# A change to a kernel

A Trainium2 kernel in Tile. Each change is traced through the code before it is run; then its result is given, and at the end why.

## The inputs

From the reference program:

~~~python
kernel_name = 'mk_adj_resnorm_d2_adj_128_e95858'
def setup_inputs(seed: int = 0):
    np.random.seed(seed)
    _w = jnp.asarray
    def _rec_inputs():
        import jax
        import jax.numpy as jnp
        _gk = jax.random.key(seed)
        x = -0.000929 + 1 * jax.random.normal(jax.random.fold_in(_gk, 1), (3327, 128), jnp.float32)
        _w = (1.0 + jnp.arange(3327, dtype=jnp.float32)) ** -0.5
        _w = _w / _w.mean()
        _pij = jnp.clip(0.00480914 * _w[:, None] * _w[None, :], 0.0, 1.0)
        _a = jax.random.uniform(jax.random.fold_in(_gk, 2), (3327, 3327)) < _pij
        _a = jnp.logical_or(_a, jnp.eye(3327, dtype=bool))
        _af = _a.astype(jnp.float32)
        adj = _af
        return x, adj
    x, adj = _rec_inputs()
    def _L0_gnn_setup():
        import jax, jax.numpy as jnp
        import numpy as np
        N = 8192
        D = 128
        EDGE_P = 0.005
        key = jax.random.key(seed)
        kx, ka, kb = jax.random.split(key, 3)
        x = jax.random.normal(kx, (N, D), dtype=jnp.float32)
        adj = (jax.random.uniform(ka, (N, N)) < EDGE_P).astype(jnp.float32)
        adj = jnp.maximum(adj, jnp.eye(N, dtype=jnp.float32))
        beta = jax.random.uniform(kb, (1,), dtype=jnp.float32)
        return {'x': x, 'adj': adj, 'beta': beta}
    _L0_gnn_all = _L0_gnn_setup()
    _L0_gnn_in = {k: v for k, v in _L0_gnn_all.items() if k in ('beta', )}
    del _L0_gnn_all
    def _L1_gnn_setup():
        import jax, jax.numpy as jnp
        import numpy as np
        N = 1024
        D = 128
        H = 8
        key = jax.random.key(seed)
        ks = jax.random.split(key, 7)
        s = (D * H) ** (-0.5)
        return {'x': jax.random.normal(ks[0], (N, D), dtype=jnp.float32), 'spatial_encoding': jax.random.normal(ks[1], (N, N), dtype=jnp.float32), 'edge_encoding': jax.random.normal(ks[2], (N, N), dtype=jnp.float32), 'Wq': jax.random.normal(ks[3], (D * H, D), dtype=jnp.float32) * s, 'Wk': jax.random.normal(ks[4], (D * H, D), dtype=jnp.float32) * s, 'Wv': jax.random.normal(ks[5], (D * H, D), dtype=jnp.float32) * s, 'Wo': jax.random.normal(ks[6], (D, D * H), dtype=jnp.float32) * s}
    _L1_gnn_all = _L1_gnn_setup()
    _L1_gnn_in = {k: v for k, v in _L1_gnn_all.items() if k in ('Wq', 'Wk', 'Wv', 'Wo', )}
    del _L1_gnn_all
    return {
        "x": x,
        "adj": adj,
        "L0_gnn_beta": _L0_gnn_in["beta"],
        "L1_gnn_Wq": _L1_gnn_in["Wq"],
        "L1_gnn_Wk": _L1_gnn_in["Wk"],
        "L1_gnn_Wv": _L1_gnn_in["Wv"],
        "L1_gnn_Wo": _L1_gnn_in["Wo"],
    }
~~~

## The kernel

This version passes the check below.

~~~python
import math
from contextlib import ExitStack
import concourse.bass as bass
import concourse.tile as tile
from concourse import mybir
from concourse.bass import ds
from concourse.masks import make_identity
from concourse._compat import with_exitstack
F32 = mybir.dt.float32
F32R = mybir.dt.float32r
BF16 = mybir.dt.bfloat16
AF = mybir.ActivationFunctionType
ALU = mybir.AluOpType
AX = mybir.AxisListType
PSUM = bass.MemoryType.PSUM
DRAM = bass.MemoryType.DRAM
P = 128
N = 3327
T = 26
NP = P * T
D = 128
H = 8
C = D * H
HG = P // H
NG = D // HG
QT = 3
NB = (T + QT - 1) // QT
G4 = D // 4
KR = 4 * H
W = 416
PC = 2 * W
NPC = NP // PC
PAD = -1.0e20
BIG = 3.0e38
EPS = 1e-5
FULL = ((0, 112), (112, P - 1))
@with_exitstack
def gnn_two_layers(
    ctx: ExitStack,
    tc: tile.TileContext,
    x: bass.AP,
    adj: bass.AP,
    beta: bass.AP,
    wqT: bass.AP,
    wkT: bass.AP,
    wvT: bass.AP,
    woT: bass.AP,
    out: bass.AP,
):
    nc = tc.nc
    const = ctx.enter_context(tc.tile_pool(name="const", bufs=1))
    dram = ctx.enter_context(tc.tile_pool(name="dram", bufs=1, space=DRAM))
    small = ctx.enter_context(tc.tile_pool(name="small", bufs=4))
    ident = const.tile([P, P], F32, name="ident")
    make_identity(nc, ident)
    two = const.tile([P, P], BF16, name="two")
    nc.vector.tensor_scalar_mul(two, ident, 2.0)
    real = const.tile([P, 1], F32, name="real")
    nc.vector.tensor_scalar(real, ident[:, P - 1 : P], -1.0, 1.0, op0=ALU.mult, op1=ALU.add)
    q_s = dram.tile([NP, C], F32, name="q_s")
    k_s = dram.tile([NP, C], F32, name="k_s")
    v_s = dram.tile([NP, C], F32, name="v_s")
    o_s = dram.tile([NP, C], F32, name="o_s")
    qp_s = dram.tile([D, H, 2, NP], F32, name="qp_s")
    kp_s = dram.tile([D, H, 2, NP], F32, name="kp_s")
    vt_s = dram.tile([G4, P, 4, T, H + 1], F32, name="vt_s")
    aT_s = dram.tile([T, P, T, P], BF16, name="aT_s")
    x1_s = dram.tile([T, P, D], F32, name="x1_s")
    def node_rows(a: bass.AP, t: int, width: int, parts: int = P, first: int = 0):
        return bass.AP(
            tensor=a.tensor,
            offset=a.offset + (first * T + t) * width,
            ap=[[T * width, parts], [1, width]],
        )
    def node_parts():
        return [(slice(a, b), T * D) for a, b in FULL] + [(slice(P - 1, P), (T - 1) * D)]
    def node_blocks(a: bass.AP, part: slice, width: int):
        return bass.AP(
            tensor=a.tensor,
            offset=a.offset + part.start * T * D,
            ap=[[T * D, part.stop - part.start], [1, width]],
        )
    def heads(a: bass.AP):
        return bass.AP(
            tensor=a.tensor,
            offset=a.offset,
            ap=[[HG * N * H, NG], [T * H, P], [N * H, HG], [1, T * H]],
        )
    def load_adj(pool, t: int):
        raw = pool.tile([P, NP], F32, name="raw")
        nc.gpsimd.memset(raw[:, N:NP], PAD)
        if t < T - 1:
            nc.sync.dma_start(raw[:, :N], node_rows(adj, t, N))
        else:
            for a, b in FULL:
                nc.sync.dma_start(raw[a:b, :N], node_rows(adj, t, N, b - a, a))
            nc.sync.dma_start(raw[P - 1 : P, :N], node_rows(adj, t - 1, N, 1, P - 1))
        return raw
    def every(a: bass.AP, t: int):
        return a.rearrange("r (p t) -> r t p", t=T)[:, t, :]
    def layernorm(dst: bass.AP, src: bass.AP):
        stats = small.tile([P, T, nc.vector.BN_STATS_DIM], F32, name="ln_stats", bufs=1)
        mv = small.tile([P, T, nc.vector.BN_AGGR_DIM], F32, name="ln_mv", bufs=1)
        rstd = small.tile([P, T], F32, name="ln_rstd", bufs=1)
        for t in range(T):
            nc.vector.bn_stats(stats[:, t, :], src[:, t, :])
            nc.vector.bn_aggr(mv[:, t, :], stats[:, t, :])
        nc.vector.tensor_scalar(rstd, mv[:, :, 1], EPS, None, op0=ALU.add)
        nc.scalar.activation(rstd, rstd, AF.Sqrt)
        nc.vector.reciprocal(rstd, rstd)
        for t in range(T):
            nc.vector.tensor_scalar(
                dst[:, t, :],
                src[:, t, :],
                mv[:, t, 0:1],
                rstd[:, t : t + 1],
                op0=ALU.subtract,
                op1=ALU.mult,
            )
    def copy(i: int, dst: bass.AP, src: bass.AP):
        if i % 2:
            nc.scalar.copy(dst, src)
        else:
            nc.vector.tensor_copy(dst, src)
    def piece(a: bass.AP, j: int):
        return a[:, j * PC : (j + 1) * PC].rearrange("p (a b) -> p a b", a=2)
    def turn(ps, block, c: int):
        n = min(4, T - 4 * c)
        tp = ps.tile([P, 4, P], F32, name="tp")
        for i in range(n):
            nc.tensor.transpose(tp[:, i, :], block(4 * c + i), ident)
        return tp[:, :n, :], 4 * c, 4 * c + n
    NCH = (T + 3) // 4
    with ExitStack() as l0:
        big = l0.enter_context(tc.tile_pool(name="l0_big", bufs=1))
        adj_raw = l0.enter_context(tc.tile_pool(name="adj_raw", bufs=3))
        work = l0.enter_context(tc.tile_pool(name="l0_work", bufs=2))
        one_n = l0.enter_context(tc.tile_pool(name="l0_n", bufs=1))
        ptp = l0.enter_context(tc.tile_pool(name="l0_pt", bufs=2))
        ps_sc = l0.enter_context(tc.tile_pool(name="l0_sc", bufs=2, space=PSUM))
        ps_tp = l0.enter_context(tc.tile_pool(name="l0_tp", bufs=2, space=PSUM))
        ps_x = l0.enter_context(tc.tile_pool(name="l0_x", bufs=1, space=PSUM))
        def score_piece(lhsT, rhs, j):
            sc = ps_sc.tile([P, 2, 512], F32, name="sc")
            for i in range(2):
                c = j * PC + i * W
                nc.tensor.matmul(sc[:, i, :W], lhsT, rhs[:, c : c + W], start=True, stop=True)
            return sc[:, :, :W]
        class Tile0:
            pass
        tiles = [Tile0() for _ in range(T)]
        half = NP // 2
        def load(t: int):
            u = tiles[t]
            u.raw = load_adj(adj_raw, t)
            u.xr = ptp.tile([P, D], F32, name="xr", bufs=5)
            if t < T - 1:
                nc.sync.dma_start(u.xr, node_rows(x, t, D))
            else:
                nc.gpsimd.memset(u.xr, 0.0)
                nc.sync.dma_start(u.xr[: P - 1], node_rows(x, t, D, P - 1))
        def adj_chunk(t: int, c: int):
            u = tiles[t]
            if c == 0:
                u.aT = ptp.tile([P, T, P], BF16, name="aT", bufs=1)
            tp, a, b = turn(ps_tp, lambda k: every(u.raw, k), c)
            nc.scalar.copy(u.aT[:, a:b, :], tp)
            if c == NCH - 1:
                nc.sync.dma_start(aT_s[t], u.aT)
        def mask(t: int):
            u = tiles[t]
            nc.scalar.activation(u.raw, u.raw, AF.Identity, bias=minus, scale=1.0e9)
        def inverse_log(t: int):
            u = tiles[t]
            u.y = work.tile([P, NP], F32, name="y")
            nc.scalar.activation(u.y, norm_k, AF.Ln, bias=norm_c[:, t : t + 1])
        def part_of(i: int):
            return slice(i * half, (i + 1) * half)
        def inverse_exp(t: int, i: int):
            y = tiles[t].y[:, part_of(i)]
            nc.scalar.activation(y, y, AF.Exp, scale=-1.0)
        def inverse_product(t: int, i: int):
            u = tiles[t]
            if i == 0:
                u.n = one_n.tile([P, NP], F32, name="n")
            h = part_of(i)
            nc.vector.scalar_tensor_tensor(
                u.n[:, h], norm_k[:, h], norm_c[:, t : t + 1], u.y[:, h], op0=ALU.add, op1=ALU.mult
            )
        def inverse_newton(t: int, i: int):
            u = tiles[t]
            y = u.y[:, part_of(i)]
            nc.vector.scalar_tensor_tensor(
                y, u.n[:, part_of(i)], -2.0, y, op0=ALU.add, op1=ALU.mult
            )
        def scores(t: int, j: int):
            u = tiles[t]
            if j == 0:
                u.s = work.tile([P, NP], F32, name="s")
                u.mn = small.tile([P, NPC], F32, name="mn")
            sc = score_piece(every(xT, t), xT, j)
            nc.vector.scalar_tensor_tensor(
                piece(u.s, j), sc, by_q[:, t : t + 1], piece(u.y, j), op0=ALU.mult, op1=ALU.mult
            )
            nc.vector.tensor_tensor_reduce(
                out=piece(u.s, j),
                in0=piece(u.s, j),
                in1=piece(u.raw, j),
                scale=-1.0,
                scalar=BIG if j == 0 else u.mn[:, j - 1 : j],
                op0=ALU.add,
                op1=ALU.min,
                accum_out=u.mn[:, j : j + 1],
            )
        def weights(t: int, i: int):
            u = tiles[t]
            if i == 0:
                u.den = small.tile([P, 2], F32, name="den0")
            part = u.s[:, part_of(i)]
            nc.scalar.activation(
                part, part, AF.Exp, bias=u.mn[:, NPC - 1 : NPC], scale=-1.0,
                accum_out=u.den[:, i : i + 1],
            )
        def turn_weights(t: int, c: int):
            u = tiles[t]
            if c == 0:
                u.pts = {}
            tp, a, b = turn(ps_tp, lambda k: u.s[:, k * P : (k + 1) * P], c)
            u.pts[c] = ptp.tile([P, 4, P], F32, name="pt")[:, : b - a, :], a, b
            if c in (3, 5):
                nc.scalar.copy(u.pts[c][0], tp)
            else:
                nc.vector.tensor_copy(u.pts[c][0], tp)
        def weigh0(t: int, c: int):
            u = tiles[t]
            if c == 0:
                u.acc = ps_x.tile([P, 512], F32, name="acc0")[:, :D]
            pt, a, b = u.pts.pop(c)
            for k in range(a, b):
                nc.tensor.matmul(
                    u.acc, pt[:, k - a, :], xn[:, k, :], start=(k == 0), stop=(k == T - 1)
                )
        def norm_begin(t: int):
            u = tiles[t]
            rden = small.tile([P, 1], F32, name="rden0")
            nc.vector.tensor_reduce(rden, u.den, axis=AX.X, op=ALU.add)
            nc.vector.reciprocal(rden, rden)
            u.hid = small.tile([P, D], F32, name="hid")
            nc.vector.scalar_tensor_tensor(u.hid, u.acc, rden, u.xr, op0=ALU.mult, op1=ALU.add)
            stats = small.tile([P, nc.vector.BN_STATS_DIM], F32, name="stats0")
            u.mv = small.tile([P, nc.vector.BN_AGGR_DIM], F32, name="mv0")
            nc.vector.bn_stats(stats, u.hid)
            nc.vector.bn_aggr(u.mv, stats)
            u.var = small.tile([P, 1], F32, name="var0")
            nc.vector.tensor_scalar(u.var, u.mv[:, 1:2], EPS, None, op0=ALU.add)
        def norm_root(t: int):
            u = tiles[t]
            u.r = small.tile([P, 1], F32, name="r0")
            nc.scalar.activation(u.r, u.var, AF.Ln)
            nc.scalar.activation(u.r, u.r, AF.Exp, scale=-0.5)
        def norm_end(t: int):
            u = tiles[t]
            w = small.tile([P, 1], F32, name="w0")
            nc.vector.tensor_mul(w, u.r, u.r)
            nc.vector.tensor_mul(w, w, u.var)
            nc.vector.tensor_scalar(w, w, -0.5, 1.5, op0=ALU.mult, op1=ALU.add)
            nc.vector.tensor_mul(u.r, u.r, w)
            u.x1 = ptp.tile([P, D], F32, name="x1")
            nc.vector.tensor_scalar(
                u.x1, u.hid, u.mv[:, 0:1], u.r, op0=ALU.subtract, op1=ALU.mult
            )
            nc.sync.dma_start(x1_s[t], u.x1)
        def project_turn(t: int):
            u = tiles[t]
            tp = ps_x.tile([P, 512], F32, name="pq")
            nc.tensor.transpose(tp[:, :P], u.x1, ident)
            u.x1T = ptp.tile([P, P], F32, name="x1T")
            nc.scalar.copy(u.x1T, tp[:, :P])
        def project(t: int, k: int):
            u = tiles[t]
            n, i = divmod(k, 2)
            if i == 0:
                u.row = ptp.tile([P, C], F32, name="row")
            cols = slice(i * 512, (i + 1) * 512)
            pq = ps_x.tile([P, 512], F32, name="pq")
            nc.tensor.matmul(pq, u.x1T, ws[n][:, cols], start=True, stop=True)
            nc.scalar.activation(
                u.row[:, cols], pq, AF.Copy, scale=float(D) ** -0.5 if n == 0 else 1.0
            )
            if i == 1:
                nc.sync.dma_start(node_rows((q_s, k_s, v_s)[n], t, C), u.row)
        with tc.manual_schedule(
            engines={
                mybir.EngineType.PE,
                mybir.EngineType.Activation,
                mybir.EngineType.DVE,
                mybir.EngineType.Pool,
            }
        ):
            xn = big.tile([P, T, D], F32, name="xn")
            nc.gpsimd.memset(xn[:, T - 1, :], 0.0)
            w = (T - 1) * P
            nc.sync.dma_start(xn[:, : T - 1, :], x[:w].rearrange("(t p) d -> p t d", p=P))
            nc.sync.dma_start(xn[: N - w, T - 1, :], x[w:])
            xs = work.tile([P, T, D], F32, name="s")
            nc.gpsimd.memset(xs[:, T - 1, :], 0.0)
            xf = xs.rearrange("p t d -> p (t d)")
            for part, width in node_parts():
                nc.sync.dma_start(xf[part, :width], node_blocks(x, part, width))
            nbeta = const.tile([P, 1], F32, name="nbeta")
            nc.sync.dma_start(
                nbeta, bass.AP(tensor=beta.tensor, offset=beta.offset, ap=[[0, P], [1, 1]])
            )
            ones = const.tile([P, P], F32, name="ones")
            nc.gpsimd.memset(ones, 1.0)
            minus = const.tile([P, 1], F32, name="minus")
            nc.gpsimd.memset(minus, -1.0e9)
            for t in range(3):
                load(t)
            ws = []
            for name, wT in (("wq", wqT), ("wk", wkT), ("wv", wvT)):
                wt = big.tile([P, C], F32, name=name)
                nc.sync.dma_start(wt, wT)
                ws.append(wt)
            nc.gpsimd.tensor_mul(xs, xs, xs)
            norm_q = const.tile([P, T], F32, name="norm_q")
            nc.vector.reduce_sum(norm_q, xs, axis=AX.X)
            nc.scalar.activation(norm_q, norm_q, AF.Sqrt)
            nc.vector.tensor_scalar_max(norm_q, norm_q, 1e-20)
            by_q = const.tile([P, T], F32, name="by_q")
            nc.vector.reciprocal(by_q, norm_q)
            norm_c = const.tile([P, T], F32, name="norm_c")
            nc.vector.tensor_scalar_mul(norm_c, by_q, 1e-7)
            nc.vector.tensor_scalar(by_q, by_q, nbeta, -1.0, op0=ALU.mult, op1=ALU.mult)
            xT = big.tile([P, NP], F32, name="xT")
            sqT = work.tile([P, NP], F32, name="s")
            for c in range(NCH):
                tp, a, b = turn(ps_tp, lambda t: xn[:, t, :], c)
                cols = slice(a * P, b * P)
                tp = tp.rearrange("p t k -> p (t k)")
                copy(c, xT[:, cols], tp)
                nc.gpsimd.tensor_mul(sqT[:, cols], xT[:, cols], xT[:, cols])
            norm_k = big.tile([P, NP], F32, name="norm_k")
            for j in range(NPC):
                nc.scalar.activation(piece(norm_k, j), score_piece(ones, sqT, j), AF.Sqrt)
            nc.scalar.preload_act_table_set("natural_log_exp_and_others")
            for t in range(-2, T + 3):
                def there(n: int):
                    return 0 <= n < T
                for k in range(8):
                    if k == 0 and there(t - 3):
                        project(t - 3, 5)
                    if k == 0 and there(t - 2):
                        norm_begin(t - 2)
                    if k == 0 and there(t - 1):
                        weights(t - 1, 0)
                        weights(t - 1, 1)
                    if k == 0 and there(t - 2):
                        norm_root(t - 2)
                    if there(t):
                        for i in {0: (0, 1), 2: (2,), 4: (3,)}.get(k, ()):
                            scores(t, i)
                    if k == 0 and there(t + 1):
                        inverse_log(t + 1)
                        inverse_exp(t + 1, 0)
                        inverse_exp(t + 1, 1)
                        mask(t + 1)
                    if k == 1 and there(t - 2):
                        norm_end(t - 2)
                    if k > 0 and there(t - 1):
                        turn_weights(t - 1, k - 1)
                        if k > 1:
                            weigh0(t - 1, k - 2)
                    if k == 3 and there(t - 2):
                        project_turn(t - 2)
                    if there(t + 1):
                        for step, i in {
                            3: ((inverse_product, 0),),
                            4: ((inverse_newton, 0),),
                            5: ((inverse_product, 1),),
                            6: ((inverse_newton, 1),),
                        }.get(k, ()):
                            step(t + 1, i)
                    if there(t + 2):
                        for i in {4: (0, 1), 5: (2, 3), 6: (4, 5), 7: (6,)}.get(k, ()):
                            adj_chunk(t + 2, i)
                    if k == 5 and there(t + 3) and t >= 0:
                        load(t + 3)
                    if k > 2 and there(t - 2):
                        project(t - 2, k - 3)
                if there(t - 1):
                    weigh0(t - 1, NCH - 1)
    with ExitStack() as at:
        keys = at.enter_context(tc.tile_pool(name="at_k", bufs=3))
        fix = at.enter_context(tc.tile_pool(name="at_fix", bufs=1))
        sm = at.enter_context(tc.tile_pool(name="at_sm", bufs=2))
        ps_m = at.enter_context(tc.tile_pool(name="at_m", bufs=1, space=PSUM))
        QB = QT * P
        AHEAD, LAG = 7, 2
        parts = []
        for i in range(2):
            three = sm.tile([P, QT, 4, 32], BF16, name=f"parts{i}", bufs=1)
            nc.vector.memset(three, 0.0)
            parts.append(three)
        aT = fix.tile([P, T, QB], BF16, name="aT1")
        eT = fix.tile([P, T, QB], F32, name="eT1")
        units = [(b, g) for b in range(NB) for g in range(G4)]
        NU = len(units)
        def width(b):
            return min(QT, T - b * QT) * P
        def load_adj_tile(b, j):
            w = width(b)
            nc.sync.dma_start(
                aT[:, j, :w].rearrange("p (q n) -> p q n", n=P),
                aT_s[b * QT : b * QT + w // P, :, j].rearrange("q p n -> p q n"),
            )
        def exp_adj_tile(b, j):
            w = width(b)
            nc.scalar.activation(eT[:, j, :w], aT[:, j, :w], AF.Exp, scale=2.0)
        class Unit:
            pass
        def load_unit(i):
            b, g = units[i]
            u = Unit()
            u.i, u.b, u.g = i, b, g
            u.nq = width(b)
            u.nt = u.nq // P
            u.kx = keys.tile([P, NP], F32R, name="kx")
            u.qx = keys.tile([P, QB], F32R, name="qx")
            kx, qx = u.kx.bitcast(F32), u.qx.bitcast(F32)
            for c in range(2):
                nc.sync.dma_start(
                    kx.rearrange("(y c) n -> c y n", c=2)[c],
                    kp_s[4 * g : 4 * g + 4].rearrange("d f r n -> (d f r) n"),
                )
                for r in range(2):
                    nc.sync.dma_start(
                        qx.rearrange("(y r c) n -> r c y n", r=2, c=2)[r, c, :, : u.nq],
                        qp_s[4 * g : 4 * g + 4, :, c, b * QB : b * QB + u.nq].rearrange(
                            "d f n -> (d f) n"
                        ),
                    )
            u.vt = keys.tile([P, 4, T, H + 1], F32, name="vt")
            nc.sync.dma_start(u.vt, vt_s[g])
            if g % 2 == 0:
                load_unit.mx = sm.tile([P, 2, 4, QT, 7], F32, name="mx")
            u.mx_both = load_unit.mx
            u.mx = u.mx_both[:, g % 2]
            u.cx = sm.tile([P, QB], BF16, name="cx")
            return u
        def rows(a):
            return slice(32 * a, 32 * a + KR)
        def max_steps(u, w):
            if width(units[u][0]) == 2 * P:
                full = [((q,), c) for q in range(2) for c in range(6)] + [((0, 1), 6)]
                pairs = [x for v in (u, w) for k in full for x in ((v, (2, 3), *k), None)]
                ones = [(v, (a,), *k) for v in (u, w) for k in full for a in range(2)]
                return list(zip(pairs, ones))
            full = [((q,), c) for q in range(3) for c in range(6)]
            left = ((0, 1), 6)
            def one(v, hs, ks):
                return [(v, (a,), *k) for k in ks for a in hs]
            lo, hi = (0, 1), (2, 3)
            pairs = [(u, lo, *k) for k in full[:12]] + [(u, lo, (2,), 6)]
            ones = one(u, hi, full[13:] + [left]) + one(u, lo, full[12:] + [left])
            pairs += [(u, hi, *k) for k in full[:13]] + [(u, hi, (2,), 6)]
            pairs += [(w, hi, *k) for k in full[:12]]
            ones += one(w, lo, full[13:] + [left])
            pairs += [(w, lo, *k) for k in full[:13]]
            ones += one(w, hi, full[12:] + [left])
            assert len(pairs) == len(ones) == 2 * T
            return list(zip(pairs, ones))
        def max_product(u, dst, a, q, c):
            k0, k1 = (c * 512, c * 512 + 512) if c < 6 else (3072, NP)
            nc.tensor.matmul(
                dst,
                u.qx[rows(a), q * P : (q + 1) * P],
                u.kx[rows(a), k0:k1],
                start=True,
                stop=True,
            )
        def max_pair(i, hs, qs, c):
            u = us[i]
            m = ps_m.tile([P, 2, 512], F32, name="m2")
            h = slice(hs[0], hs[1] + 1)
            if c < 6:
                for k, a in enumerate(hs):
                    max_product(u, m[:, k], a, qs[0], c)
                nc.vector.tensor_reduce(u.mx[:, h, qs[0], c], m, axis=AX.X, op=ALU.max)
                return
            if len(qs) == 2:
                parts_of, dst = [(u, q) for q in qs], u.mx[:, h, qs[0] : qs[1] + 1, c]
            else:
                both = (u, us[i + 1])
                parts_of = [(v, qs[0]) for v in both]
                dst = u.mx_both[:, :, h, qs[0], c].rearrange("p v h -> p h v")
            for x, (v, q) in enumerate(parts_of):
                for k, a in enumerate(hs):
                    max_product(v, m[:, k, x * 256 : (x + 1) * 256], a, q, c)
            nc.vector.tensor_reduce(
                dst, m.rearrange("p a (x k) -> p a x k", x=2), axis=AX.X, op=ALU.max
            )
        def max_single(i, hs, qs, c):
            u = us[i]
            m = ps_m.tile([P, 512], F32, name="m1")
            a = hs[0]
            if c < 6:
                max_product(u, m, a, qs[0], c)
                nc.vector.tensor_reduce(u.mx[:, a, qs[0], c : c + 1], m, axis=AX.X, op=ALU.max)
            else:
                for i, q in enumerate(qs):
                    max_product(u, m[:, i * 256 : (i + 1) * 256], a, q, c)
                nc.vector.tensor_reduce(
                    u.mx[:, a, qs[0] : qs[1] + 1, c],
                    m.rearrange("p (q k) -> p q k", q=2),
                    axis=AX.X,
                    op=ALU.max,
                )
        def shift_parts(u):
            neg = sm.tile([P, 4, QT], F32, name="neg")
            nc.vector.tensor_reduce(
                neg[:, :, : u.nt], u.mx[:, :, : u.nt], axis=AX.X, op=ALU.max, negate=True
            )
            neg = neg[:, :, : u.nt]
            t = parts[u.i % 2].rearrange("p q h x -> p h q x")[:, :, : u.nt]
            rest = sm.tile([P, 4, QT], F32, name="rest")
            rest = rest[:, :, : u.nt]
            nc.gpsimd.tensor_copy(t[:, :, :, 0], neg)
            nc.gpsimd.tensor_tensor(rest, neg, t[:, :, :, 0], ALU.subtract)
            nc.gpsimd.tensor_copy(t[:, :, :, 1], rest)
            nc.gpsimd.tensor_tensor(t[:, :, :, 2], rest, t[:, :, :, 1], ALU.subtract)
        def shift_turn(u, q, dst, start):
            for h in range(4):
                r = slice(32 * h, 32 * h + 32)
                nc.tensor.matmul(
                    dst[r],
                    parts[u.i % 2][:, q, h],
                    unit,
                    start=start,
                    stop=True,
                    tile_position=(0, 32 * h),
                    skip_group_check=True,
                )
        def add_adj(e, u, j):
            for c in range(4):
                r = slice(32 * c, 32 * c + 32)
                nc.tensor.matmul(
                    e[r, : u.nq],
                    two[:, r],
                    aT[:, j, : u.nq],
                    start=False,
                    stop=True,
                    tile_position=(0, 32 * c),
                    skip_group_check=True,
                )
        def shifts(u, es, hs):
            for e, a in zip(es, hs):
                r = slice(32 * a, 32 * a + 3)
                nc.tensor.matmul(
                    e[:, : u.nq], one[r], u.cx[r, : u.nq], start=True, stop=False, skip_group_check=True
                )
        def scores(u, j, es, hs, stop):
            for e, a in zip(es, hs):
                nc.tensor.matmul(
                    e[:, : u.nq],
                    u.kx[rows(a), j * P : (j + 1) * P],
                    u.qx[rows(a), : u.nq],
                    start=False,
                    stop=stop,
                    skip_group_check=True,
                )
        def weigh(u, j, pts):
            for h in range(4):
                nc.tensor.matmul(
                    acc[32 * h : 32 * h + H + 1, : u.nq],
                    u.vt[:, h, j],
                    pts[h // 2][:, h % 2, : u.nq],
                    start=(j == 0),
                    stop=(j == T - 1),
                    tile_position=(0, 32 * h),
                )
        def take(u):
            u.ot = sm.tile([P, QB], F32, name="ot")
            nc.scalar.copy(u.ot[:, : u.nq], acc[:, : u.nq])
        def values_turn(u, dst, start):
            for q in range(u.nt):
                for c in range(4):
                    k = q * P + 32 * c
                    nc.tensor.matmul(
                        dst[32 * c : 32 * c + 32, 36 * q : 36 * q + 36],
                        u.ot[:, k : k + 32],
                        nine.rearrange("p h r -> p (h r)"),
                        start=start,
                        stop=True,
                        tile_position=(0, 32 * c),
                        skip_group_check=True,
                    )
        def finish(u, src):
            of = sm.tile([P, QT, 4, H + 1], F32, name="of")
            nc.scalar.copy(of[:, : u.nt].rearrange("p q h r -> p (q h r)"), src[:, : 36 * u.nt])
            by = of.rearrange("p q h r -> p h q r")[:, :, : u.nt]
            ob = sm.tile([P, 4, QT, H], F32, name="ob")
            rec = sm.tile([P, 4, QT], F32, name="rec")
            nc.vector.reciprocal(rec[:, :, : u.nt], by[:, :, :, H])
            nc.gpsimd.tensor_tensor(
                ob[:, :, : u.nt],
                by[:, :, :, :H],
                rec[:, :, : u.nt].unsqueeze(3).to_broadcast([P, 4, u.nt, H]),
                ALU.mult,
            )
            dst = bass.AP(
                tensor=o_s.tensor,
                offset=o_s.offset + 4 * u.g * N * H + u.b * QT * H,
                ap=[[T * H, P], [N * H, 4], [1, u.nt * H]],
            )
            src = ob.rearrange("p h q f -> p h (q f)")
            if u.b < NB - 1:
                nc.sync.dma_start(dst, src)
            else:
                for a, b in FULL:
                    nc.sync.dma_start(dst[a:b], src[a:b, :, : u.nt * H])
                w = (u.nt - 1) * H
                nc.sync.dma_start(dst[P - 1 : P, :, :w], src[P - 1 : P, :, :w])
        with tc.manual_schedule(
            engines={
                mybir.EngineType.PE,
                mybir.EngineType.Activation,
                mybir.EngineType.DVE,
                mybir.EngineType.Pool,
            }
        ):
            us = {}
            steps = {}
            def max_step(k):
                i, j = divmod(k, 2 * T)
                if 2 * i >= NU:
                    return None
                if j == 0:
                    steps[i] = max_steps(2 * i, 2 * i + 1)
                return steps[i][j]
            def first_max(k):
                pair, single = max_step(k)
                max_pair(*pair)
                max_single(*single)
                if k == T:
                    shift_parts(us[0])
            with ExitStack() as pr:
                work = pr.enter_context(tc.tile_pool(name="pr_work", bufs=2))
                ps_tp = pr.enter_context(tc.tile_pool(name="pr_tp", bufs=4, space=PSUM))
                def prepare(g, src, dst):
                    nat = work.tile([P, HG, T * H], F32, name="nat")
                    nc.sync.dma_start(nat, heads(src)[g])
                    by_t = work.tile([P, T, P], F32, name="by_t", bufs=1)
                    nc.gpsimd.tensor_copy(
                        by_t.rearrange("p t (g h) -> p g t h", h=H),
                        nat.rearrange("p g (t h) -> p g t h", h=H),
                    )
                    for c in range(NCH):
                        tp, a, b = turn(ps_tp, lambda t: by_t[:, t], c)
                        tp = tp.rearrange("p t k -> p (t k)")
                        cols = slice(a * P, b * P)
                        n = (b - a) * P
                        high = work.tile([P, 512], F32R, name="high", bufs=4)[:, :n]
                        low = work.tile([P, 512], F32R, name="low", bufs=4)[:, :n]
                        nc.scalar.copy(high, tp)
                        nc.vector.tensor_sub(low, tp, high.bitcast(F32))
                        for i, part in enumerate((high, low)):
                            if b == T:
                                nc.vector.tensor_copy(
                                    part[:, n - 1 : n], part[:, n - 1 - P : n - P].bitcast(F32)
                                )
                            nc.sync.dma_start(
                                dst[g * HG : (g + 1) * HG, :, i, cols].rearrange(
                                    "d f n -> (d f) n"
                                ),
                                part.bitcast(F32),
                            )
                def prepare_values(g):
                    nat = work.tile([P, HG, T * H], F32, name="nat")
                    nc.sync.dma_start(nat, heads(v_s)[g])
                    for q in range(HG // 4):
                        vals = work.tile([P, 4, T, H + 1], F32, name="vals")
                        nc.gpsimd.memset(vals[:, :, :, H : H + 1], 1.0)
                        nc.gpsimd.tensor_copy(
                            vals[:, :, :, :H],
                            nat[:, 4 * q : 4 * q + 4].rearrange("p g (t h) -> p g t h", h=H),
                        )
                        nc.vector.tensor_scalar_mul(vals[:, :, T - 1], vals[:, :, T - 1], real)
                        nc.sync.dma_start(vt_s[4 * g + q], vals)
                k = 0
                for g in range(NG):
                    for src, dst in ((k_s, kp_s), (q_s, qp_s)):
                        prepare(g, src, dst)
                        for _ in range(3 if g > 1 else 0):
                            if k < T + AHEAD:
                                first_max(k)
                                k += 1
                    prepare_values(g)
                    if g == 0:
                        us[0], us[1] = load_unit(0), load_unit(1)
                        for j in range(T):
                            load_adj_tile(0, j)
                    if 0 < g < 5:
                        for j in range(7 * (g - 1), min(7 * g, T)):
                            exp_adj_tile(0, j)
                while k < T + AHEAD:
                    first_max(k)
                    k += 1
            pp = at.enter_context(tc.tile_pool(name="at_p", bufs=4))
            ps_a = at.enter_context(tc.tile_pool(name="at_a", bufs=2, space=PSUM))
            ps_b = at.enter_context(tc.tile_pool(name="at_b", bufs=1, space=PSUM))
            ps_o = at.enter_context(tc.tile_pool(name="at_o", bufs=1, space=PSUM))
            acc = ps_o.tile([P, 512], F32, name="acc")
            nc.vector.memset(acc, 0.0)
            one = fix.tile([P, P], BF16, name="one")
            nc.vector.tensor_copy(one, ones)
            unit = fix.tile([P, P], BF16, name="unit")
            nc.vector.tensor_copy(unit, ident)
            nine = fix.tile([P, 4, H + 1], F32, name="nine")
            nc.vector.tensor_copy(
                nine, ident.rearrange("p (h x) -> p h x", h=4)[:, :, : H + 1]
            )
            def new_a():
                return [ps_a.tile([P, 512], F32, name="ea") for _ in range(2)]
            e = ps_b.tile([P, 2, 512], F32, name="eb")
            for q in range(QT):
                shift_turn(us[0], q, e[:, 0, q * P : (q + 1) * P], True)
            nc.scalar.copy(us[0].cx, e[:, 0, :QB])
            todo = []
            turn = []
            done = None
            for s in range(NU * T + LAG):
                i, j = divmod(s, T)
                u = us.get(i)
                if u is not None:
                    if j == 2 and i + 2 < NU:
                        us[i + 2] = load_unit(i + 2)
                    k = s + T + AHEAD
                    pair, single = max_step(k) or (None, None)
                    early = pair is not None and pair[1] == (0, 1)
                    e_b = ps_b.tile([P, 2, 512], F32, name="eb")
                    b01 = [e_b[:, x] for x in range(2)]
                    shifts(u, b01, (2, 3))
                    if early:
                        max_pair(*pair)
                    elif single is not None:
                        max_single(*single)
                    scores(u, j, b01, (2, 3), True)
                    pt_b = pp.tile([P, 2, QB], F32, name="pb")
                    nc.scalar.activation(pt_b[:, :, : u.nq], e_b[:, :, : u.nq], AF.Exp)
                    nc.gpsimd.tensor_tensor(
                        pt_b[:, :, : u.nq],
                        pt_b[:, :, : u.nq],
                        eT[:, j, : u.nq].unsqueeze(1).to_broadcast([P, 2, u.nq]),
                        ALU.mult,
                    )
                    e_a = new_a()
                    if early:
                        max_single(*single)
                    elif pair is not None:
                        max_pair(*pair)
                    shifts(u, e_a, (0, 1))
                    scores(u, j, e_a, (0, 1), False)
                    free = e_a[0][:, QB:]
                    x = us.get(i + 1)
                    copies = []
                    q = j - (T - 4)
                    if x is not None and 0 <= q < x.nt:
                        shift_turn(x, q, free, False)
                        copies.append(
                            lambda: nc.scalar.copy(x.cx[:, q * P : (q + 1) * P], free)
                        )
                    if j == T - 6 and done is not None:
                        values_turn(done, free, False)
                        copies.append(lambda: finish(done, free))
                    pt_a = pp.tile([P, 2, QB], F32, name="pa")
                    for h, e in enumerate(e_a):
                        add_adj(e, u, j)
                    for h, e in enumerate(e_a):
                        nc.scalar.activation(pt_a[:, h, : u.nq], e[:, : u.nq], AF.Exp)
                    for f in copies:
                        f()
                    todo.append((u, j, (pt_a, pt_b)))
                    if k % (2 * T) in (T, 2 * T - 1):
                        v = us.get(k // (2 * T) * 2 + (k % (2 * T) > T))
                        if v is not None:
                            shift_parts(v)
                if s >= LAG:
                    w = todo.pop(0)
                    weigh(*w)
                    if w[1] == T - 1:
                        take(w[0])
                        done = us.pop(w[0].i)
                if turn and turn[0][0] <= s:
                    exp_adj_tile(*turn.pop(0)[1:])
                if u is not None and i + 1 < NU and units[i + 1][0] != u.b:
                    load_adj_tile(u.b + 1, j)
                    turn.append((s + 5, u.b + 1, j))
            e = ps_b.tile([P, 2, 512], F32, name="eb")
            values_turn(done, e[:, 0], True)
            finish(done, e[:, 0])
    with ExitStack() as fi:
        big = fi.enter_context(tc.tile_pool(name="fi_big", bufs=1))
        work = fi.enter_context(tc.tile_pool(name="fi_work", bufs=3))
        ps = fi.enter_context(tc.tile_pool(name="fi_ps", bufs=2, space=PSUM))
        ps_tp = fi.enter_context(tc.tile_pool(name="fi_tp", bufs=2, space=PSUM))
        wo = big.tile([P, H, D], F32, name="wo")
        nc.sync.dma_start(wo, woT.rearrange("(m p) c -> p m c", p=P))
        hid = big.tile([P, T, D], F32, name="hid1")
        for t in range(T):
            row = work.tile([P, C], F32, name="orow")
            if t < T - 1:
                nc.sync.dma_start(row, node_rows(o_s, t, C))
            else:
                for a, b in FULL:
                    nc.sync.dma_start(row[a:b], node_rows(o_s, t, C, b - a, a))
                nc.sync.dma_start(row[P - 1 : P], node_rows(o_s, t - 1, C, 1, P - 1))
            x1 = work.tile([P, D], F32, name="x1r")
            nc.sync.dma_start(x1, x1_s[t])
            oT = work.tile([P, H, P], F32, name="oT")
            for half_i in range(2):
                tp = ps_tp.tile([P, 4, P], F32, name="otp")
                for i in range(4):
                    m = 4 * half_i + i
                    nc.tensor.transpose(tp[:, i, :], row[:, m * P : (m + 1) * P], ident)
                copy(half_i, oT[:, 4 * half_i : 4 * half_i + 4, :], tp)
            pp = ps.tile([P, D], F32, name="pp")
            for m in range(H):
                nc.tensor.matmul(pp, oT[:, m, :], wo[:, m, :], start=(m == 0), stop=(m == H - 1))
            nc.vector.tensor_add(hid[:, t, :], pp, x1)
        res = big.tile([P, T, D], F32, name="res")
        layernorm(res, hid)
        rf = res.rearrange("p t d -> p (t d)")
        for part, width in node_parts():
            nc.sync.dma_start(node_blocks(out, part, width), rf[part, :width])
_OUT = ((N, D), "float32")
def kernel(x, adj, L0_gnn_beta, L1_gnn_Wq, L1_gnn_Wk, L1_gnn_Wv, L1_gnn_Wo):
    import numpy as np
    import concourse.bacc as bacc
    from concourse.bass_utils import run_bass_kernel_spmd
    given = {
        "x": x,
        "adj": adj,
        "beta": L0_gnn_beta,
        "wqT": np.asarray(L1_gnn_Wq).T,
        "wkT": np.asarray(L1_gnn_Wk).T,
        "wvT": np.asarray(L1_gnn_Wv).T,
        "woT": np.asarray(L1_gnn_Wo).T,
    }
    nc = bacc.Bacc("TRN2", target_bir_lowering=False, num_devices=1)
    arrays, args = {}, []
    for name, a in given.items():
        a = np.ascontiguousarray(a)
        arrays[f"in_{name}_dram"] = a
        args.append(
            nc.dram_tensor(
                f"in_{name}_dram", a.shape, mybir.dt.from_np(a.dtype), kind="ExternalInput"
            ).ap()
        )
    shape, dtype = _OUT
    args.append(
        nc.dram_tensor("out_0_dram", shape, mybir.dt.from_np(np.dtype(dtype)), kind="ExternalOutput").ap()
    )
    with tile.TileContext(nc) as tc:
        gnn_two_layers(tc, *args)
    r = run_bass_kernel_spmd(nc, [arrays], core_ids=[0])
    return r.results[0]["out_0_dram"]
~~~

## The check

Each version is built for the chip and then run in the instruction-level simulator with its race detector on. The run must end, and the outputs must be finite and agree with the reference within bounds. A version can fail by a data race, a semaphore race, a deadlock, NaN or inf, wrong values, a read of memory that it has not written, or a refusal by the build. The simulator fills memory that was never written with NaN and refuses most reads of bytes that still belong to an earlier tile. Tile gives a tile its slot at its first write; tiles of one tag take their slots in the order in which the code first writes them, while other ready work may be reordered; a deadlock over slots is found when the kernel is built. The race detector takes semaphore waits and drains, with what follows from them, as order. Queue order serves between TensorE's matmuls and transposes, except in the row-tile case below; on another engine it does not order a compute instruction's write after an earlier compute instruction's read, whatever the distance. It also counts as data races, when nothing orders them, two engines on one PSUM bank and 32-partition quadrant, reads included; two matmuls from different row tiles of one tiling mode into one bank and quadrant; and two Pool instructions in which different Q7 cores both read or both write the same 16 partitions, the cores being counted from each operand's start partition. A wait on an engine's compute instruction covers its earlier compute instructions. Most reads of SBUF or PSUM bytes last written under another tensor's name are refused, padding included.

## Change 1, to the kernel above

~~~diff
--- before.py
+++ after.py
@@ -55,6 +55,8 @@
     make_identity(nc, ident)
     two = const.tile([P, P], BF16, name="two")
     nc.vector.tensor_scalar_mul(two, ident, 2.0)
+    unit = const.tile([P, P], BF16, name="unit")
+    nc.vector.tensor_copy(unit, ident)
     real = const.tile([P, 1], F32, name="real")
     nc.vector.tensor_scalar(real, ident[:, P - 1 : P], -1.0, 1.0, op0=ALU.mult, op1=ALU.add)
     q_s = dram.tile([NP, C], F32, name="q_s")
@@ -86,16 +88,14 @@
             offset=a.offset,
             ap=[[HG * N * H, NG], [T * H, P], [N * H, HG], [1, T * H]],
         )
-    def load_adj(pool, t: int):
-        raw = pool.tile([P, NP], F32, name="raw")
+    def load_adj(raw, engine, t: int):
         nc.gpsimd.memset(raw[:, N:NP], PAD)
         if t < T - 1:
-            nc.sync.dma_start(raw[:, :N], node_rows(adj, t, N))
+            engine.dma_start(raw[:, :N], node_rows(adj, t, N))
         else:
             for a, b in FULL:
-                nc.sync.dma_start(raw[a:b, :N], node_rows(adj, t, N, b - a, a))
-            nc.sync.dma_start(raw[P - 1 : P, :N], node_rows(adj, t - 1, N, 1, P - 1))
-        return raw
+                engine.dma_start(raw[a:b, :N], node_rows(adj, t, N, b - a, a))
+            engine.dma_start(raw[P - 1 : P, :N], node_rows(adj, t - 1, N, 1, P - 1))
     def every(a: bass.AP, t: int):
         return a.rearrange("r (p t) -> r t p", t=T)[:, t, :]
     def layernorm(dst: bass.AP, src: bass.AP):
@@ -152,7 +152,10 @@
         half = NP // 2
         def load(t: int):
             u = tiles[t]
-            u.raw = load_adj(adj_raw, t)
+            u.raw = adj_raw.tile([P, NP], F32, name="raw")
+            load_adj(u.raw, nc.sync, t)
+            u.bits = adj_raw.tile([P, NP], BF16, name="bits", bufs=2)
+            load_adj(u.bits, nc.gpsimd, t)
             u.xr = ptp.tile([P, D], F32, name="xr", bufs=5)
             if t < T - 1:
                 nc.sync.dma_start(u.xr, node_rows(x, t, D))
@@ -163,8 +166,11 @@
             u = tiles[t]
             if c == 0:
                 u.aT = ptp.tile([P, T, P], BF16, name="aT", bufs=1)
-            tp, a, b = turn(ps_tp, lambda k: every(u.raw, k), c)
-            nc.scalar.copy(u.aT[:, a:b, :], tp)
+            a, b = 4 * c, min(4 * c + 4, T)
+            tp = ps_tp.tile([P, 4, P], F32, name="tp")
+            for k in range(a, b):
+                nc.tensor.matmul(tp[:, k - a], every(u.bits, k), unit, start=True, stop=True)
+            nc.scalar.copy(u.aT[:, a:b, :], tp[:, : b - a])
             if c == NCH - 1:
                 nc.sync.dma_start(aT_s[t], u.aT)
         def mask(t: int):
@@ -714,8 +720,6 @@
             nc.vector.memset(acc, 0.0)
             one = fix.tile([P, P], BF16, name="one")
             nc.vector.tensor_copy(one, ones)
-            unit = fix.tile([P, P], BF16, name="unit")
-            nc.vector.tensor_copy(unit, ident)
             nine = fix.tile([P, 4, H + 1], F32, name="nine")
             nc.vector.tensor_copy(
                 nine, ident.rearrange("p (h x) -> p h x", h=4)[:, :, : H + 1]
@@ -755,11 +759,11 @@
                         ALU.mult,
                     )
                     e_a = new_a()
+                    shifts(u, e_a, (0, 1))
                     if early:
                         max_single(*single)
                     elif pair is not None:
                         max_pair(*pair)
-                    shifts(u, e_a, (0, 1))
                     scores(u, j, e_a, (0, 1), False)
                     free = e_a[0][:, QB:]
                     x = us.get(i + 1)
~~~

### Trace

1. The diff, hunk by hunk.
   - Top of the body: `unit`, a BF16 [128,128] identity, is now written into pool `const` by `nc.vector.tensor_copy(unit, ident)`.
   - `load_adj` takes a destination and an issuing engine. The memset of columns 3327:3328 stays on Pool, and the copies go to `engine`.
   - `load` fills `u.raw` (tag `raw`, 3 slots) through `nc.sync`, then `u.bits` (tag `bits`, BF16 [128,3328], `bufs=2`) through `nc.gpsimd`.
   - `adj_chunk` replaces the fp32 transposes of `u.raw` with matmuls of `u.bits` by `unit` into `tp`.
   - The later `unit` in pool `fix` is removed.
   - In the attention loop, `shifts(u, e_a, (0, 1))` moves ahead of the max products.

2. Is `unit` written before each read? `make_identity(nc, ident)` fills `ident` and the DVE copy follows. The readers are `adj_chunk` and, much later, `shift_turn`. Both see the same Python name, because the nested functions close over the outer variable. `const` is never closed before them. Values 0 and 1 are exact in BF16. This closes on the new `tensor_copy` line.

3. Is the casting DMA legal? The source `adj` is fp32 and the destination is BF16. The Trainium skill's DMA page ties a cast to SWDGE, that is, to a DMA issued from GpSimd. `load_adj(u.bits, nc.gpsimd, t)` is that form. `node_rows(adj, t, N)` gives [128, 3327], as does `raw[:, :N]`. For t = 25 the rows go 0:112, 112:127 and then 127 from t−1 = 24, so all partitions are written. The memset fills column 3327. PAD −1e20 is within BF16's range.

4. Are the new matmuls right? `every(u.bits, k)` is [128,128] with a step of 26 elements. The stationary operand is BF16 and the moving `unit` is BF16, so the types match. The result is `bits.T @ I`, which equals the transpose. PAD times 0 is 0, with no inf. Adjacency 0/1 is exact.

   `tp` is [128,4,128] F32, or 2048 bytes, one bank. Each of the four matmuls has `start=True` on its own 128 columns. A later start clears bits but not data, and none of them accumulates. For c = 6, a = 24 and b = 26, so two matmuls run and the copy reads `tp[:, :2]`. The values close as correct.

5. Space in the first stage, per partition.
   - `l0_big`: xn 13312 + three weights 12288 + xT 13312 + norm_k 13312 = 52224.
   - `adj_raw`: 3 × 13312 = 39936, plus the new 2 × 6656 = 13312.
   - `l0_work`: 4 × 13312 = 53248. `l0_n`: 13312.
   - `l0_pt`: xr 2560, aT 6656, pt 4096, x1 1024, x1T 1024, row 8192, together 23552.
   - The sum is 195584. `const` and `small` add about 6 KB, giving roughly 201.7 KB against about 212,800 bytes. More than 5 KiB remains, so space closes.

6. Slots of `bits` in the prologue. `for t in range(3): load(t)` runs inside `tc.manual_schedule`, whose engines include Pool and PE.
   - load(0): Pool memset of bits0, slot 0, then its Pool DMA.
   - load(1): Pool memset of bits1, slot 1, then its DMA.
   - load(2): Pool memset of bits2 is its first write and needs a slot. With `bufs=2` it must wait until bits0 is released.
   
   The tag `raw` has 3 slots, so raw0, raw1 and raw2 do not wait. What releases bits0? Its only readers are the matmuls of `adj_chunk(0, c)`. These are written in the main loop at t = −2, under `if there(t + 2)`, for k = 4 to 7. The last is `adj_chunk(0, 6)` at k = 7.

7. Can PE reach `adj_chunk(0, 6)` while Pool waits? In code order PE has, after the loads:
   - seven `turn` calls on `xn`;
   - four `score_piece(ones, sqT, j)` calls, each with two matmuls that read `sqT`;
   - only then the loop with `adj_chunk(0, ...)`.
   
   `sqT` is written by `nc.gpsimd.tensor_mul(sqT[:, cols], xT[:, cols], xT[:, cols])`, a Pool instruction. It stands after load(2)'s memset, as does `nc.gpsimd.tensor_mul(xs, xs, xs)`.

8. The cycle is therefore as follows.
   - Pool: memset of bits2 waits for the release of bits0.
   - Release of bits0 waits for PE's `adj_chunk(0, 6)`.
   - PE stands at `score_piece(ones, sqT, 0)`, which waits for `sqT`.
   - `sqT` waits for Pool, which stands at the memset of bits2.
   
   Is there a way round by reordering? Ready work may be reordered in general, but Pool and PE are both named in `engines=` of the manual schedule. That points to their instructions keeping code order. The hand-interleaved k steps of the loop make sense only on that reading. The definition of `manual_schedule` is not printed, so this part is inferred. A second dependency follows the same path: `by_q`, `norm_c` and `norm_k` all sit behind Pool's products.

9. Would the steady state work? load(t+3) at k = 5 with t = 0 loads bits3, which needs the slot of bits1. Its readers `adj_chunk(1, ...)` ran at t = −1, before t = 0. For t = 22, load(25) needs the slot of bits23, whose readers ran at t = 21. The loop closes, so only the third prologue load is short of a slot.

10. The moved `shifts`. `e_a` takes two `ea` slots, released by the preceding step's `Exp` into `pt_a` and by `copies`, all on Activation. Those wait on scores and `add_adj` of the earlier step, which PE has already passed. They do not wait on this step's max products.

    `shifts` writes the two `ea` banks with `start=True`, and the max products write `m1` or `m2`, different banks. `scores` still follows with `start=False` onto bits that `shifts` set. Head 0 and head 1 use different banks, so no two row tiles share one. This hunk closes.

11. Weighing. Values, dtypes, space and the attention reorder hold up. The fault is three `load` calls ahead of the loop against two `bits` slots. The waiting memset sits on Pool in front of the `sqT` products that PE needs before it can free bits0. Under per-engine code order this cycle holds on every schedule and would be met while the kernel is built. The remaining doubt is whether Pool's order is really fixed. The forecast is a deadlock.

Verdict before the run: it deadlocks (chance of passing: 8 in 100).

### Result

The version deadlocked.

~~~text
DeadlockException: Deadlock detected!
Tile tp_180 (needed by I-181, InstMatmult from kernel.py::131) is waiting for a slot of tag 'tp' (without tag= or offset=, a tile's tag is its name) of pool 'l0_tp' (bufs=2); all of that tag's slots are held by tp_166, tp_173.
Tile bits_143 (needed by I-144, InstMemset from kernel.py::92) is waiting for a slot of tag 'bits' (without tag= or offset=, a tile's tag is its name) of pool 'adj_raw' (bufs=2); all of that tag's slots are held by bits_127, bits_135.
Tile raw_381 (needed by I-383, InstDMACopy from kernel.py::94) is waiting for a slot of tag 'raw' (without tag= or offset=, a tile's tag is its name) of pool 'adj_raw' (bufs=3); all of that tag's slots are held by raw_124, raw_132, raw_140.
Tile xr_717 (needed by I-718, InstDMACopy from kernel.py::161) is waiting for a slot of tag 'xr' (without tag= or offset=, a tile's tag is its name) of pool 'l0_pt' (bufs=5); all of that tag's slots are held by xr_130, xr_138, xr_146, xr_387, xr_524.
If the tiles on a line above must be live at the same time, raise bufs= for their tag or give some of them another tag.
  line 868, in kernel: with tile.TileContext(nc) as tc:
~~~

## Trying a fix

Steps 6 to 8 found this fault: bits_143, load(2)'s tile, waits while bits_127 and bits_135 hold both slots. PE stops earlier than step 8 says, at tp_180; raw_381 and xr_717 follow. A repair must supply a third slot, matching the three prologue loads.

~~~diff
--- before.py
+++ after.py
@@ -155,5 +155,5 @@
             u.raw = adj_raw.tile([P, NP], F32, name="raw")
             load_adj(u.raw, nc.sync, t)
-            u.bits = adj_raw.tile([P, NP], BF16, name="bits", bufs=2)
+            u.bits = adj_raw.tile([P, NP], BF16, name="bits", bufs=3)
             load_adj(u.bits, nc.gpsimd, t)
             u.xr = ptp.tile([P, D], F32, name="xr", bufs=5)
~~~

Three prologue loads meet three slots, so Pool reaches the xs and sqT products. load(3) at t = 0 reuses bits0, last read at t = -2, so later loads fit too. The slot adds 6656 bytes: 195584 becomes 202240, and about 6 KB of const and small gives some 208 KB against about 212,800 bytes. Padding is the space risk. The casting copies and the moved shifts have not yet run, but both close on reading. Chance of passing: 86 in 100.

The patched version passed the check.

The run confirms that three `bits` slots end the deadlock and that the larger space total fits; it was not run on a chip. The patch cures the fault for the check and adds no order. It gives up 6656 bytes per partition. "A repair must supply a third slot" is too strong: two slots would also serve if tile 2 were loaded after `adj_chunk(0, 6)`. The moved `shifts` was not tested alone.

## Why change 1 failed

The rule comes from the message and the code: two slots cannot serve a third first write when the release it needs lies behind it. That Pool, DVE, Activation and PE keep code order is inferred from `manual_schedule`, whose definition is not printed.

Before the change `adj_chunk` read `u.raw`, and tag `raw` had as many slots as the prologue has loads.

On a chip. The build stops while the instructions are being ordered, so no program exists and nothing reaches a chip.

The trace in hindsight. Steps 6 and 7 decided it and hold. Step 8 is false in "PE stands at `score_piece(ones, sqT, 0)`": PE stops earlier, at the third of seven `turn` calls on `xn`, for want of a `tp` slot. The link back to Pool is likely `xs` to `reduce_sum(norm_q, xs)` on DVE, then `norm_q`'s Sqrt on Activation, with the `copy` calls that would free `tp` behind these; the trace put `sqT` there.

Steps 7 and 8 rested on a guess about code order under `manual_schedule`; the deadlock agrees with it. The space sum of 195584 bytes recounts correctly. The patched version keeps the casting DMA, the BF16 matmuls and the moved `shifts`, which supports steps 3, 4 and 10 in the simulator.

To carry over. Count a tag's first writes before its first release. Where they outnumber its slots, check whether the work that leads to that release can go ahead while the extra first write waits; where an engine keeps code order, nothing behind the waiting write on that engine can.
